# A change to a kernel

A Trainium2 kernel in raw Bass. Each change is traced through the code before it is run; then its result is given, and at the end why.

## The inputs

From the reference program:

~~~python
kernel_name = 'mk_pixart_seq_d2_seqx_r4_b3f794'
~~~

The reference program's inputs, by name, type and shape:

~~~text
x: float32 [2, 1024, 256]
cond_1024: float32 [2, 256]
ctx_1024: float32 [2, 154, 256]
L0_xcond_ln_gamma: float32 [256]
L0_xcond_ln_beta: float32 [256]
L0_xcond_Wq: float32 [256, 256]
L0_xcond_Wk: float32 [256, 256]
L0_xcond_Wv: float32 [256, 256]
L0_xcond_router_W: float32 [768, 3]
L0_xcond_router_b: float32 [3]
L0_xcond_e_w1: float32 [3, 768, 512]
L0_xcond_e_b1: float32 [3, 512]
L0_xcond_e_w2: float32 [3, 512, 256]
L0_xcond_e_b2: float32 [3, 256]
L0_xcond_gate_w1: float32 [768, 256]
L0_xcond_gate_b1: float32 [256]
L0_xcond_gate_w2: float32 [256, 256]
L0_xcond_gate_b2: float32 [256]
L0_xcond_out_w: float32 [256, 256]
L0_xcond_out_b: float32 [256]
L1_xcond_Wq: float32 [256, 256]
L1_xcond_bq: float32 [256]
L1_xcond_Wkv: float32 [256, 512]
L1_xcond_bkv: float32 [512]
L1_xcond_Wp: float32 [256, 256]
L1_xcond_bp: float32 [256]
L1_xcond_Wss_q: float32 [256, 512]
L1_xcond_bss_q: float32 [512]
L1_xcond_Wss_kv: float32 [256, 512]
L1_xcond_bss_kv: float32 [512]
~~~

## The kernel

This version passes the check below. Parts that the changes do not touch are left out, as marked.

~~~python
from contextlib import ExitStack
import concourse.bass as bass
from concourse import mybir
F32 = mybir.dt.float32
F32R = mybir.dt.float32r
ALU = mybir.AluOpType
ACT = mybir.ActivationFunctionType
AX = mybir.AxisListType
P = 128
BATCH, SEQ, D, CTX = 2, 1024, 256, 154
KC = D // P
TILE = 256
NSUB = TILE // P
TPB = SEQ // TILE
NT = BATCH * TPB
TAIL = CTX - P
EXPERTS, RH = 3, 512
ZCOLS = D + EXPERTS * RH
UCOLS = 256
NU = ZCOLS // UCOLS
HEADS, DH = 16, D // 16
PAIRS = HEADS // 2
GROUPS = HEADS // 4
STACK = 96
# ... lines 25 to 33 left out
MRING = 3
MODS = 4
LAST = NT - 1
# ... lines 37 to 41 left out
C_VEC = 151
# ... lines 43 to 45 left out
C_RW = C_VEC + 26
C_RB = C_RW + 18
# ... lines 48 to 52 left out
    row = np.arange(P)
# ... lines 54 to 69 left out
def packed(np, v):
    rows = lambda w: w.reshape(-1, P, w.shape[-1]).transpose(1, 0, 2)
    columns = lambda w: w.reshape(-1, P).T
# ... lines 73 to 92 left out
    proj = np.zeros((4, 32, GROUPS, D), np.float32)
# ... lines 94 to 108 left out
STEPS = {
    "tensor": {
# ... lines 111 to 119 left out
        "keyx": ["t"],
        "key": ["k", "v", "vt"],
        "bias2": ["m"],
# ... lines 123 to 129 stand in the diff
        "query": ["q"],
        "most": ["s"],
# ... lines 132 to 243 left out
LOOP = 2 * NU
AGAIN = TPB - 1
# ... lines 246 to 252 stand in the diff
    "score": (32, 32.1, 32.1, 32.7, 33.5, 33.7, 34.2, 34.3, 34.3, 35.4, 35.5, 35.6),
    "value": (33.88, 34.18, 35.92, 36.25), "raw": (35.5, 36.9), "sum": (35.3, 36.4), "sums": (38.1, 47.7),
    "out": (38.34, 56.69), "outl": (43.37, 97.85), "proj": 43.6, "last": (16, 59.3), "reload": 45.3, "init": 5.2,
}
PLAN_OF = {
    0: {
        "most": (21.92, 23.13, 24.17, 24.59, 25.33, 27.11, 27.44, 28.14), "qlow": 19.3, "query": 19.9, "qn": 17.5,
# ... lines 260 to 266 stand in the diff
    },
    5: {
        "value": (33.8, 34.8, 35.8, 36),
    },
    6: {
        "init": 6.5, "score": (30.5, 30.6, 30.6, 31.3, 31.4, 31.6, 31.9, 31.9, 31.9, 32.5, 32.6, 33),
        "raw": (34.4, 34.5), "proj": 47.7, "most": (21.9, 22, 24.8, 25.8, 26.5, 27.3, 27.4, 28), "ln": 0.9,
        "value": (31.83, 31.84, 34.15, 34.75), "norm": 1.79, "stack": (16.3, 16.7, 21.5, 21.9),
    },
    7: {
# ... lines 277 to 283 stand in the diff
SETUP = {
    "vw": (1.6, 3, 3.8, 4.5, 6.1, 7.7, 8.2), "vt": (0.8, 2, 2.9, 3.9, 7.1, 9.1, 10.7),
    "unit": (0.99, 2.23, 3.75, 4.08, 9.23, 9.4, 9.94), "w2": (7.4, 10.3, 11.1, 13, 14.2, 17.9), "norm": -0.3,
    "low": 1.7, "att": 2, "prob": 2.8, "route": 3.8, "logit": 4.75, "cb": 4.3, "bq": 12.2, "split": (8.74, 13.12),
    "keyn": (11.4, 12.5), "keyx": (12.4, 13.8), "key": (13.4, 17.8), "mod": (9.2, 9.6, 10.3, 10.6), "ck": 10.8,
# ... lines 289 to 295 stand in the diff
def schedule():
    table = []
    def place(slot, *keys):
        for key in keys:
            table.append((slot, key))
# ... lines 301 to 327 left out
    for t in range(NT):
        at = FIRST + LOOP * t
# ... lines 330 to 358 left out
        for h in range(parts_of(t)):
            for name in ("row", "dup", "sums", "out", "outl"):
                place(at + plan(t, name)[h], (name, t, h))
        place(at + plan(t, "proj"), ("proj" if t < LAST else "lead", t))
        if t == LAST:
            for i in range(2):
# ... lines 365 to 370 stand in the diff
    def delay(key):
        return delays.get(f"{key[0]}_last" if key[1] == LAST else key[0], delays.get(key[0], 0.0))
    placed = [(slot + delay(key), key) for slot, key in schedule()]
    placed.sort(key=lambda item: item[0])
# ... lines 375 to 388 left out
def build(nc, a, out):
    with ExitStack() as ctx:
# ... lines 391 to 395 left out
        O = psum("token_bank", [P, 512])
        H = psum("head_bank", [P, 512])
        S = psum("score_banks", [P, MRING, 512])
# ... lines 399 to 401 left out
        at = [(nc.sbuf_base + 63) // 64 * 64]
        def put(name, shape, dt=F32, offset=None):
            size = 4
            for n in shape[1:]:
                size *= n
            o = at[0] if offset is None else offset
            if offset is None:
                at[0] += (size + 31) // 32 * 32
            return nc.alloc_sbuf_tensor_at(name, shape, dt, offset=o)
        def run(start, parts):
            made = []
            for name, shape, dt in parts:
                made.append(put(name, shape, dt, offset=start))
                size = 4
                for n in shape[1:]:
                    size *= n
                start += (size + 31) // 32 * 32
            return made + [start]
        CN = put("constants", [P, NCONST])
        ident = CN[:, C_ID:C_ID + P]
        GAM, BET, BQ0, BK = (CN[:, C_VEC + i:C_VEC + i + KC] for i in (V_GAMMA, V_BETA, V_BQ, V_BK))
        CO = CN[:, C_VEC + V_COND:C_VEC + V_COND + BATCH * KC].rearrange("p (b k) -> p k b", k=KC)
        B2T = CN[:, C_VEC + V_B2:C_VEC + V_B2 + EXPERTS * KC].rearrange("p (e k) -> p k e", k=KC)
        BSS = CN[:, C_VEC + V_BSS:C_VEC + V_BSS + 8]
        RW = CN[:, C_RW:C_RW + 18].rearrange("p (k e) -> p k e", e=EXPERTS)
        RB = CN[:, C_RB:C_RB + EXPERTS]
# ... lines 428 to 438 left out
        WQh = put("query_w_high", [P, KC, D], F32R)
        WQl = put("query_w_low", [P, KC, D], F32R)
# ... lines 441 to 447 stand in the diff
        VA = [put(f"head_values{b}", [P, HEADS, 2 * DH]) for b in range(BATCH)]
        VT = [put(f"head_values_tail{b}", [P, HEADS, 2 * DH]) for b in range(BATCH)]
        CB = put("second_bias", [P, D], F32R)
        BSEL = put("bias_rows", [P, 2 + EXPERTS], F32R)
# ... lines 452 to 454 left out
        MOD = put("modulation", [P, 8, BATCH])
# ... lines 456 to 464 left out
        TC = put("condition_tanh", [P, KC, BATCH])
        ST2 = put("stats2", [P, 2, 6])
# ... lines 467 to 473 stand in the diff
        MX = put("head_maxima", [P, NSUB, HEADS])
        WSS = put("modulation_w_raw", [P, 2, KC, 2 * D], offset=at[0] + 2 * 4 * NSUB * D)
        X = put("tokens", [P, SLOTS, NSUB, D])
# ... lines 477 to 487 stand in the diff
        FW0, FW1, OW, used1 = run(keys1_at, [
            ("context_and_value_w", [P, KC * 160 + KC * D], F32), ("context_and_key_w", [P, KC * 160 + KC * D], F32),
            ("out_w_raw", [P, KC, D], F32)])
# ... lines 491 to 497 stand in the diff
        G = put("gate", [P, NSUB, D])
        high_at = at[0]
# ... lines 500 to 503 left out
        PTh = put("probs_T_high", [P, 2, TILE], F32R)
        PTl = put("probs_T_low", [P, 2, TILE], F32R)
        PTD = put("probs_T_tail", [P, 2, TILE], F32R)
        EB = put("exps", [P, NSUB, CTX], offset=at[0])
        xhat_at = at[0]
# ... lines 509 to 523 stand in the diff
            ("outs_low", [P, GROUPS, TILE], F32R)])
        SDL, AHL, ALL, _ = run(weights_at, [
# ... lines 526 to 541 left out
        NMS, SELT, SELB, after = run(weights_at + 2 * 4 * KC * ZCOLS + 4 * ZCOLS, [
            ("max_halves", [MROWS, 2, TILE], F32R), ("head_rows_of_tails", [MROWS, PAIRS // 2, P], F32R), ("head_rows", [MROWS, PAIRS], F32R)])
# ... lines 544 to 547 left out
        XH2, KX, K1, after = run(R1, [("x_hat2", [P, 2, D], F32), ("ctx_mod_T", [P, KC, 224], F32),
                                      ("keys1", [P, KC, KCOLS], F32)])
        keep = R1 + 3 * 4 * KC * TILE
        assert after <= keep
        KMH, KML, VTM, after = run(keep, [("keys1_high", [P, KC, 2, CTX], F32R), ("keys1_low", [P, KC, 2, CTX], F32R),
                                          ("tail_values", [P, D], F32)])
# ... lines 554 to 564 stand in the diff
        PP = put("pair_rows", [KROWS, 2, CTX], F32R)
        BX = put("expert_bias", [P, 2, D], offset=bias_at)
        BX3 = put("expert_bias3", [P, D], offset=columns_at)
        steps_of = {}
        def step_sem(engine, stage):
            made = sem(f"{engine}_{stage}")
# ... lines 571 to 577 stand in the diff
        (scalar_cv, scalar_ck, scalar_fold, scalar_gsplit, scalar_unit, scalar_vw, scalar_vt, scalar_w2,
         scalar_silu, scalar_split, scalar_keyx, scalar_bias2, scalar_norm, scalar_low, scalar_att,
# ... lines 580 to 591 left out
        vector_results = sem("vector_results")
# ... lines 593 to 620 left out
        def upto(semaphore, key, step):
            names = steps_of[id(semaphore)]
            return instance(key) * len(names) + names.index(step) + 1
        ring_of = ring_users()
        class Count:
            n = 0
            def one(self):
                self.n += 1
                return 1
# ... lines 630 to 676 left out
        def _(sp):
# ... lines 678 to 729 left out
            def pair_keys(key):
# ... lines 731 to 754 left out
            def row(key):
# ... lines 756 to 759 left out
                high, low, rows = row_source(t, h)
# ... lines 761 to 765 left out
            def unstack(key):
                sp.wait_ge(gpsimd_zero, upto(gpsimd_zero, key, "l1"))
                for r in range(GROUPS):
                    rows = slice(32 * r, 32 * r + 32)
# ... lines 770 to 774 left out
            def proj(key):
# ... lines 776 to 789 left out
                    sp.wait_ge(tensor_key, upto(tensor_key, ("key", 1), "vt"))
# ... lines 791 to 800 left out
        def _(act):
            def setup(key):
                act.dma_start(BR[:, :], a["hidden_bias"]).then_inc(hidden_bias_loaded, 16)
            def silu(key):
                act.wait_ge(small_loaded, 16)
                nc.scalar.activation(TC[:, :, :], CO[:, :, :], ACT.Tanh, scale=0.5).then_inc(scalar_silu, 1)
            def context_v(key):
                b = key[1]
# ... lines 809 to 815 stand in the diff
                act.wait_ge(tensor_ck, upto(tensor_ck, key, "k"))
                if b:
                    act.wait_ge(tensor_fold, upto(tensor_fold, ("fold", 0), "A"))
                nc.scalar.copy(KTT[:, :, 0:CTX], S[:, 1, 0:320].rearrange("p (k n) -> p k n", k=KC)[:, :, 0:CTX]).then_inc(scalar_ck, 1)
            def fold(key):
                b = key[1]
                act.wait_ge(tensor_fold, upto(tensor_fold, key, "A"))
                nc.scalar.mul(A[:, b, :, 0:CTX], S[:, 2, 0:320].rearrange("p (k n) -> p k n", k=KC)[:, :, 0:CTX],
                              float(D) ** -0.5).then_inc(scalar_fold, 1)
            def unit(key):
                u = key[1]
                act.wait_ge(unit_loaded[u % URING], 16 * (u // URING + 1))
                nc.scalar.copy(WNh[:, :, unit_columns(u)], U[:, u % URING, 0:KC, :]).then_inc(scalar_unit, 1)
            def gate_split(key):
                act.wait_ge(gate_w_loaded, 16)
                nc.scalar.copy(GWh[:, :, :], GWR[:, :, :]).then_inc(scalar_gsplit, 1)
# ... lines 832 to 854 left out
            def expert_bias(key):
# ... lines 856 to 863 left out
            def keyx(key):
# ... lines 865 to 869 left out
                for m in range(KC):
                    nc.scalar.activation(KX[:, m, 0:CTX], S[:, 0, 160 * m:160 * m + CTX], ACT.Identity,
                                         scale=MOD[:, 4 + m, b:b + 1], bias=MOD[:, 6 + m, b:b + 1])
                    nc.scalar.activation(KX[:, m, CTX:CTX + TAIL], S[:, 0, 160 * m + P:160 * m + CTX], ACT.Identity,
                                         scale=MOD[:, 4 + m, b:b + 1], bias=MOD[:, 6 + m, b:b + 1]).then_inc(scalar_keyx, 1)
            def norm(key):
# ... lines 876 to 882 left out
            def low(key):
# ... lines 884 to 888 left out
            def att(key):
                t = key[1]
                act.wait_ge(vector_att, upto(vector_att, key, "t"))
                for s in range(NSUB):
                    nc.scalar.activation(EB[:, s, :], H[:, 256 * s:256 * s + CTX], ACT.Exp, bias=SM0[:, 0, s:s + 1],
                                         accum_out=SM0[:, 1, s:s + 1]).then_inc(scalar_att, 1)
            def route(key):
# ... lines 896 to 901 left out
            def logit(key):
                t = key[1]
                act.wait_ge(vector_logit, upto(vector_logit, key, "s"))
                for s in range(NSUB):
                    last = nc.scalar.activation(PR[:, t % 2, s, :], LG[:, s, :], ACT.Exp, bias=RT[:, 0, s:s + 1],
                                                accum_out=RT[:, 1, s:s + 1])
                last.then_inc(scalar_logit, 1)
            def hidden(key):
# ... lines 910 to 918 left out
                nc.scalar.activation(TB[:, ring(t, u), :], Z[:, hidden_bank(t, u), :], ACT.Tanh, scale=0.5).then_inc(scalar_z, 1)
            def high(key):
# ... lines 921 to 925 left out
                nc.scalar.copy(SH[:, ring(t, u), :], TB[:, ring(t, u), :]).then_inc(scalar_h, 1)
            def gate(key):
                t = key[1]
                act.wait_ge(tensor_p, upto(tensor_p, ("p", t, 0), "p"))
                if t:
                    act.wait_ge(vector_res, upto(vector_res, ("res", t - 1), "u"))
                nc.scalar.activation(G[:, :, :], halves(O[:, :]), ACT.Tanh, scale=0.25).then_inc(scalar_gate, 1)
# ... lines 933 to 939 stand in the diff
                for s in range(NSUB):
                    last = nc.scalar.activation(XH1[:, s, :], X[:, t % SLOTS, s, :], ACT.Identity, scale=RS1[:, s:s + 1],
                                                bias=SF1[:, s:s + 1])
                last.then_inc(scalar_xhat, 1)
            def qx(key):
# ... lines 945 to 947 left out
                for m in range(KC):
                    nc.scalar.mul(XQh[:, m, :], H[:, TILE * m:TILE * m + TILE], MOD[:, m, b:b + 1]).then_inc(scalar_qx, 1)
            def query(key):
# ... lines 951 to 961 left out
            def row(key):
                t, h = key[1:]
                act.wait_ge(tensor_row, upto(tensor_row, key, "m"))
                high, _, rows = row_source(t, h)
# ... lines 966 to 973 left out
                    act.wait_ge(tensor_value, upto(tensor_value, ("value", t, (w - ERING) // 3), "v"))
                elif t == LAST:
                    act.wait_ge(tensor_value, upto(tensor_value, ("value", NEXT, GROUPS - 1), "v"))
                elif t:
                    act.wait_ge(tensor_proj, upto(tensor_proj, ("proj", t - 1), "o"))
# ... lines 979 to 982 left out
                act.wait_ge(tensor_value, upto(tensor_value, ("value", t, 2 * h + 1), "v"))
# ... lines 984 to 1001 left out
        def _(dve):
            v = nc.vector
            results = Count()
            def statistics(own_sem, key, chunks, stats, mean_var, source):
                for s, rows in chunks:
                    v.bn_stats(stats[0:rows, s, :], source(s)[0:rows, :]).then_inc(vector_results, results.one())
                dve.wait_ge(vector_results, results.n)
                for s, rows in chunks:
                    v.bn_aggr(mean_var[0:rows, s, :], stats[0:rows, s, :]).then_inc(vector_results, results.one())
                dve.wait_ge(vector_results, results.n)
                v.tensor_scalar(mean_var[:, :, 1], mean_var[:, :, 1], EPS, None, ALU.add).then_inc(own_sem, 1)
            tokens = [(s, P) for s in range(NSUB)]
            def split_low(dst, full, high):
                return v.tensor_tensor(dst, full, raw(high), ALU.subtract)
            def setup(key):
# ... lines 1017 to 1024 stand in the diff
                dve.wait_ge(vector_results, results.n)
                split_low(BRL[:, :], BR[:, :], BRH[:, :]).then_inc(vector_bias1, 1)
            def silu(key):
                dve.wait_ge(scalar_silu, upto(scalar_silu, key, "tc"))
                v.scalar_tensor_tensor(out=COT[:, :, :], in0=TC[:, :, :], scalar=1.0, in1=CO[:, :, :],
                                       op0=ALU.add, op1=ALU.mult).then_inc(vector_silu, 1)
            def groups(key):
                dve.wait_ge(small_loaded, 16)
                dve.wait_ge(vector_setup, upto(vector_setup, ("setup", 0), "fill"))
# ... lines 1034 to 1042 left out
            def mod(key):
# ... lines 1044 to 1047 left out
                v.scalar_tensor_tensor(out=MOD[:, m, :], in0=S[:, i % 2, 0:2 * BATCH].rearrange("p (m b) -> p m b", m=2),
                                       scalar=0.5, in1=BSS[:, m].unsqueeze(2).to_broadcast([P, 2, BATCH]),
                                       op0=ALU.mult, op1=ALU.add).then_inc(vector_mod, 1)
            def query_bias(key):
# ... lines 1052 to 1055 left out
                v.tensor_tensor(BQ[:, :, :], S[:, 1, 0:KC * BATCH].rearrange("p (f b) -> p f b", f=KC),
                                BQ0[:, :].unsqueeze(2).to_broadcast([P, KC, BATCH]), ALU.add).then_inc(vector_bq, 1)
            def fold(key):
                b = key[1]
# ... lines 1060 to 1075 stand in the diff
                split_low(VWl[:, unit_columns(u)], w_bank(b, u), VWh[:, unit_columns(u)]).then_inc(vector_vw, 1)
            def context_tail(key):
                u = key[1]
                rows = slice(STACK, STACK + 2)
# ... lines 1080 to 1086 left out
            def w2(key):
                u = key[1]
                dve.wait_ge(scalar_w2, upto(scalar_w2, key, "h"))
                v.scalar_tensor_tensor(out=W2l[:, 2 * (u - 1):2 * u, :], in0=halves(V0[:, :]), scalar=0.25,
                                       in1=raw(W2h[:, 2 * (u - 1):2 * u, :]), op0=ALU.mult, op1=ALU.subtract).then_inc(vector_w2, 1)
# ... lines 1092 to 1110 left out
            def pair_keys(key):
# ... lines 1112 to 1150 left out
            def ln(key):
# ... lines 1152 to 1154 left out
            def att(key):
# ... lines 1156 to 1158 left out
                if t == 0:
                    dve.wait_ge(vector_fold, upto(vector_fold, ("fold", 0), "RC"))
                bank = halves(H[:, :])
                v.tensor_reduce(SM0[:, 0, :], bank[:, :, 0:CTX], AX.X, ALU.max, negate=True)
                v.tensor_tensor(LG[:, :, :], bank[:, :, CTX:CTX + EXPERTS],
                                RC[:, b, :].unsqueeze(1).to_broadcast([P, NSUB, EXPERTS]), ALU.add).then_inc(vector_att, 1)
            def prob(key):
                t = key[1]
                dve.wait_ge(scalar_att, upto(scalar_att, ("att", t), "e1"))
                v.reciprocal(SM0[:, 2, :], SM0[:, 1, :]).then_inc(vector_prob, 1)
            def route(key):
                t = key[1]
                dve.wait_ge(scalar_route, upto(scalar_route, key, "pd"))
                split_low(PTl[:, t % 2, :], H[:, 0:TILE], PTh[:, t % 2, :]).then_inc(vector_route, 1)
# ... lines 1173 to 1184 stand in the diff
                v.reciprocal(RT[:, 2, :], RT[:, 1, :]).then_inc(vector_results, results.one())
                dve.wait_ge(vector_results, results.n)
                for s in range(NSUB):
                    last = v.tensor_scalar(PR[:, t % 2, s, :], PR[:, t % 2, s, :], RT[:, 2, s:s + 1], None, ALU.mult)
                last.then_inc(vector_logit, 1)
            def hidden(key):
                t, u = key[1:]
                dve.wait_ge(scalar_z, upto(scalar_z, key, "t"))
                v.scalar_tensor_tensor(out=TB[:, ring(t, u), :], in0=TB[:, ring(t, u), :], scalar=1.0,
                                       in1=Z[:, hidden_bank(t, u), :], op0=ALU.add, op1=ALU.mult).then_inc(vector_z, 1)
            def init(key):
                t = key[1]
                dve.wait_ge(scalar_bias2, upto(scalar_bias2, ("bias2", 1), "b"))
                dve.wait_ge(vector_logit, upto(vector_logit, ("logit", t), "prob"))
                dve.wait_ge(vector_res, upto(vector_res, ("res", t - 1), "x"))
# ... lines 1200 to 1212 left out
            def evac(key):
# ... lines 1214 to 1221 left out
                for s in range(NSUB):
                    bank, p = O[:, D * s:D * s + D], PR[:, t % 2, s, j - 1:j]
# ... lines 1224 to 1229 left out
            def res(key):
# ... lines 1231 to 1253 left out
            def query(key):
# ... lines 1255 to 1267 left out
            def row(key):
                t, h = key[1:]
                high, low, rows = row_source(t, h)
# ... lines 1271 to 1273 left out
            def sums(key):
# ... lines 1275 to 1285 left out
            def outs(key):
                t, h = key[1:]
                g = groups_of(t, h)
                spread, _, _, twice = out_tiles(t)
# ... lines 1290 to 1295 left out
            def outs_low(key):
                t, h = key[1:]
                g = groups_of(t, h)
                _, high, both, twice = out_tiles(t)
# ... lines 1300 to 1307 left out
            def proj(key):
# ... lines 1309 to 1320 left out
        def _(pool):
# ... lines 1322 to 1347 left out
            def keyn(key):
# ... lines 1349 to 1351 left out
                if b:
                    pool.wait_ge(tensor_keyx, upto(tensor_keyx, ("keyx", b - 1), "t"))
# ... lines 1354 to 1361 left out
            def ln(key):
# ... lines 1363 to 1365 left out
            def zeros(key):
                p = nc.gpsimd
# ... lines 1368 to 1375 stand in the diff
            def select(key):
                pool.wait_ge(tensor_z, upto(tensor_z, ("z", LAST, NU - 1), "z"))
# ... lines 1378 to 1385 left out
            def low(key):
                t = key[1]
                pool.wait_ge(scalar_low, upto(scalar_low, key, "n"))
                nc.gpsimd.tensor_tensor(NXl[:, t % 2, :, :], NXf[:, :, :], raw(NXh[:, t % 2, :, :]), ALU.subtract).then_inc(gpsimd_low, 1)
# ... lines 1390 to 1397 left out
            def norm(key):
                t = key[1]
# ... lines 1400 to 1405 stand in the diff
                    last = nc.gpsimd.tensor_scalar(XH0[:, s, :], X[:, t % SLOTS, s, :], MV0[:, s, 0:1], RS0[:, s:s + 1],
                                                   ALU.subtract, ALU.mult)
                last.then_inc(gpsimd_norm, 1)
            def prob(key):
                t = key[1]
                pool.wait_ge(vector_prob, upto(vector_prob, key, "r"))
                if t:
                    pool.wait_ge(tensor_prob, upto(tensor_prob, ("prob", t - 1), "p"))
                else:
                    pool.wait_ge(vector_setup, upto(vector_setup, ("setup", 0), "fill"))
                scale = SM0[:, 2, :].unsqueeze(2)
                nc.gpsimd.tensor_tensor(PB[:, :, 0:P], EB[:, :, 0:P], scale.to_broadcast([P, NSUB, P]), ALU.mult)
                nc.gpsimd.tensor_tensor(PB[:, :, P:P + STACK].rearrange("p s (j n) -> p s j n", j=3)[:, :, :, 0:TAIL],
                                        EB[:, :, P:CTX].unsqueeze(2).to_broadcast([P, NSUB, 3, TAIL]),
                                        scale.unsqueeze(3).to_broadcast([P, NSUB, 3, TAIL]), ALU.mult).then_inc(gpsimd_prob, 1)
# ... lines 1421 to 1429 left out
            def sums(key):
# ... lines 1431 to 1449 left out
        def _(pe):
            mm = nc.tensor.matmul
# ... lines 1452 to 1456 left out
            def plain(out_, pairs):
                for i, (l, r) in enumerate(pairs):
                    last = mm(out_, l, r, start=(i == 0), stop=(i == len(pairs) - 1))
                return last
# ... lines 1461 to 1473 left out
            def context_k(key):
# ... lines 1475 to 1479 left out
                context_part(S[:, 1, :], b, 1).then_inc(tensor_ck, 1)
            def fold(key):
# ... lines 1482 to 1487 left out
                for m in range(KC):
                    last = plain(S[:, 2, 160 * m:160 * m + CTX],
                                 [(SCW[2][:, k, P * m:P * m + P], KTT[:, k, 0:CTX]) for k in range(KC)])
# ... lines 1491 to 1501 stand in the diff
                    pe.wait_ge(again_loaded[u % 2], 16 * (u // 2 + 1))
                    ring_free(key)
                    slices = WS[:, u % 2, :, :]
                else:
# ... lines 1506 to 1508 left out
                    elif u == 1:
                        pe.wait_ge(vector_fold, upto(vector_fold, ("fold", 0), "RC"))
# ... lines 1511 to 1513 left out
                plain(w_bank(b, u), [(VTT[b][:, k, :], slices[:, k, :]) for k in range(KC)]).then_inc(tensor_vw, 1)
# ... lines 1515 to 1570 left out
            def keyx(key):
# ... lines 1572 to 1581 left out
            def pair_keys(key):
# ... lines 1583 to 1594 left out
                plain(S[:, 2, 0:D], [(KX[:, k, 0:P], WKV[:, k, D:2 * D]) for k in range(KC)]).then_inc(tensor_key, 1)
                plain(S[:, 2, D:2 * D], [(KX[:, k, LAST_TAIL:LAST_TAIL + P], WKV[:, k, D:2 * D]) for k in range(KC)]).then_inc(tensor_key, 1)
            def expert_bias(key):
                i = key[1]
                if i:
                    pe.wait_ge(scalar_bias2, upto(scalar_bias2, ("bias2", 0), "b"))
                else:
                    pe.wait_ge(vector_w2, upto(vector_w2, ("w2", NU - 1), "l"))
                for j in range(2 - i):
                    e = 1 + 2 * i + j
                    last = mm(V0[:, D * j:D * j + D], BSEL[:, e:e + 1].to_broadcast([P, P]), CB[:, :], start=True, stop=True)
                last.then_inc(tensor_bias2, 1)
            def norm(key):
# ... lines 1608 to 1614 stand in the diff
                last.then_inc(tensor_norm, 1)
            def att(key):
                t = key[1]
                b = t // TPB
                pe.wait_ge(scalar_norm, upto(scalar_norm, ("norm", t), "n1"))
                if t >= 2:
                    pe.wait_ge(vector_query, upto(vector_query, ("query", t - 2), "q1"))
                if t % TPB == 0:
                    pe.wait_ge(vector_fold, upto(vector_fold, ("fold", b), "RC"))
                    pe.wait_ge(scalar_fold, upto(scalar_fold, ("fold", b), "A"))
# ... lines 1625 to 1628 left out
            def prob(key):
                t = key[1]
                pe.wait_ge(gpsimd_prob, upto(gpsimd_prob, key, "p"))
                for s in range(NSUB):
# ... lines 1633 to 1649 stand in the diff
                for m in range(KC):
                    exact(half, (WNh[:, m, c], WNl[:, m, c]), (NXh[:, t % 2, m, :], NXl[:, t % 2, m, :]), m == 0, False)
                b = t // TPB
                exact(half, (VWh[:, c], VWl[:, c]), (PTh[:, t % 2, :], PTl[:, t % 2, :]), False, False)
                return mm(half, VWD[0:BROWS, b, c], PTD[0:BROWS, t % 2, :], start=False, stop=True)
            def hidden_first(key):
                t, u = key[1:]
                g = NU * t + u
                if u == 0:
                    pe.wait_ge(gpsimd_low, upto(gpsimd_low, ("low", t), "n"))
                    pe.wait_ge(vector_route, upto(vector_route, ("route", t), "dl"))
# ... lines 1661 to 1677 left out
            def second(key):
# ... lines 1679 to 1695 left out
                for i in range(2):
                    wh, wl = (GWh[:, i, :], GWl[:, i, :]) if u == 0 else (W2h[:, 2 * (u - 1) + i, :], W2l[:, 2 * (u - 1) + i, :])
                    for s in range(NSUB):
                        c = slice(TILE * i + P * s, TILE * i + P * s + P)
                        bank = O[:, D * s:D * s + D]
# ... lines 1701 to 1705 left out
            def qx(key):
                t = key[1]
                pe.wait_ge(scalar_xhat, upto(scalar_xhat, ("xhat", t), "xh"))
# ... lines 1709 to 1715 stand in the diff
                    for s in range(NSUB):
                        last = pe.transpose(H[:, TILE * m + P * s:TILE * m + P * s + P], XH1[:, s, P * m:P * m + P], ident)
                last.then_inc(tensor_qx, 1)
            def query(key):
# ... lines 1720 to 1742 left out
            def most(key):
# ... lines 1744 to 1756 left out
                bank = S[:, ring_of[key][0], 0:2 * CTX]
                if t == LAST:
                    r, f = divmod(c, 2)
                    columns = slice(P * s, P * s + P)
# ... lines 1761 to 1764 left out
            def row(key):
                t, h = key[1:]
                rows = row_source(t, h)[2]
# ... lines 1768 to 1772 left out
            def score(key):
# ... lines 1774 to 1784 left out
                for j in range(2):
# ... lines 1786 to 1788 left out
                    bank = S[:, ring_of[key][0], TILE * j:TILE * j + TILE]
# ... lines 1790 to 1797 left out
            def value(key):
# ... lines 1799 to 1827 left out
            def proj(key):
# ... lines 1829 to 1848 left out
            def fill(key):
                if key[1] == 0:
                    pe.wait_ge(vector_evac, upto(vector_evac, ("evac", LAST, EXPERTS), "o"))
# ... lines 1852 to 1858 stand in the diff
                if key[0] in parts:
                    parts[key[0]](key)
# ... lines 1861 to 1866 left out
    for name, value in packed(np, inputs).items():
# ... lines 1868 to 1873 left out
~~~

## The check

Each version is built for the chip and then run in the instruction-level simulator with its race detector on. The run must end, and the outputs must be finite and agree with the reference within bounds. A version can fail by a data race, a semaphore race, a deadlock, NaN or inf, wrong values, a read of memory that it has not written, or a refusal by the build. The simulator fills memory that was never written with NaN and refuses most reads of bytes that still belong to an earlier tile. The race detector takes semaphore waits and drains, with what follows from them, as order. Queue order serves between TensorE's matmuls and transposes, except in the row-tile case below; on another engine it does not order a compute instruction's write after an earlier compute instruction's read, whatever the distance. It also counts as data races, when nothing orders them, two engines on one PSUM bank and 32-partition quadrant, reads included; two matmuls from different row tiles of one tiling mode into one bank and quadrant; and two Pool instructions in which different Q7 cores both read or both write the same 16 partitions, the cores being counted from each operand's start partition. A wait on an engine's compute instruction covers its earlier compute instructions. Most reads of SBUF or PSUM bytes last written under another tensor's name are refused, padding included.

## Change 1, to the kernel above

~~~diff
--- before.py
+++ after.py
@@ -123,7 +123,7 @@
         "norm": ["t"],
         "att": ["s"],
         "prob": ["p"],
-        "logit": ["l"],
+        "rows": ["r"],
         "z": ["z"],
         "p": ["p"],
         "qx": ["t"],
@@ -246,7 +246,7 @@
 FIRST = 5
 PLAN = {
     "dup": (37.2, 49.2), "za": -0.4, "step": 1.99, "z": 0.38, "h": 1.5, "p": 3.3, "again": -6.4, "vw": -38.8,
-    "ln": 0.2, "norm": 1.6, "low": 6.6, "att": 7.9, "prob": 9.1, "route": 12.3, "logit": 14.4, "res": 17.4,
+    "ln": 0.2, "norm": 1.6, "low": 6.6, "att": 7.9, "prob": 9.1, "route": 12.3, "rows": 13.4, "logit": 12.8, "res": 17.4,
     "qn": 18.4, "shift": 18.5, "xhat": 19.3, "qx": 19.54, "qlow": 20.1, "query": 20.7,
     "most": (22.11, 22.29, 23.89, 24.92, 26.01, 26.34, 27.35, 28.05), "row": (29.2, 30.6),
     "stack": (15.3, 16.8, 20.9, 23.1),
@@ -260,7 +260,7 @@
         "h": 1.3, "qx": 18.7, "xhat": 18.2,
     },
     1: {
-        "logit": 15.4, "z": 0.62,
+        "z": 0.62,
     },
     3: {
         "vw": 0.9,
@@ -277,7 +277,7 @@
         "route": 13.2, "most": (19.2, 19.2, 19.3, 19.4, 19.4, 19.6, 20.3, 20.5), "init": 5.6, "sums": (28.4, 36),
         "za": -0.73, "score": (22.06, 22.59, 22.73, 23.07, 23.16, 23.16, 23.63, 23.73, 24.03, 24.23, 24.34, 24.54),
         "outl": (33.4, 33.8), "row": (19.96, 21.53), "h": 1.2, "p": 3.5, "last": (39.5, 39.7), "query": 18.06,
-        "xhat": 17.7, "ln": 0.5, "value": (23.2, 23.5, 24.7, 25.8), "proj": 38, "logit": 14.9, "out": (27.3, 33.2),
+        "xhat": 17.7, "ln": 0.5, "value": (23.2, 23.5, 24.7, 25.8), "proj": 38, "logit": 13.2, "out": (27.3, 33.2),
         "raw": (23.1, 28.7), "qlow": 18, "qx": 17.62, "dup": (24.9, 28.7), "step": 1.96,
     },
 }
@@ -289,7 +289,7 @@
     "fold": (0.6, 12), "late": (6.6, 14.9), "ln": -6.8, "silu": -0, "group": 1.1, "gsplit": 5.6, "setup2": -12,
     "bias1": -7.9,
     "fill": (120.23, 120.27, 120.77, 120.82, 121.09, 121.76, 121.98, 127.05, 127.63, 128.86, 129.54, 129.71, 131.45, 131.47),
-    "sel": 114.7, "unstack": 105, "bias2": (26.4, 26.7), "zero": 102.7,
+    "sel": 114.7, "unstack": 105, "bias2": (26.4, 26.7), "zero": 103.2,
 }
 def parts_of(t):
     return 2 if t == LAST else 1
@@ -365,6 +365,7 @@
                 place(at + plan(t, "last")[i], ("last", i))
         elif t + SLOTS < NT:
             place(at + plan(t, "reload"), ("reload", t))
+    place(FIRST + LOOP * AGAIN + PLAN["rows"], ("rows", 0))
     return table
 def order(engine):
     delays = DELAY[engine]
@@ -441,7 +442,6 @@
         WPh = put("proj_w_high", [P, GROUPS, D], F32R)
         WPl = put("proj_w_low", [P, GROUPS, D], F32R)
         A = put("score_w", [P, BATCH, KC, CTX + EXPERTS])
-        VRC = put("router_context", [P, BATCH, 2, 8], F32R)
         RC = put("router_const", [P, BATCH, EXPERTS])
         keys_at = at[0]
         KS = [put(f"pair_keys{b}", [KROWS, PAIRS, 2, CTX], F32R) for b in range(BATCH)]
@@ -467,7 +467,7 @@
         MV2 = put("mean_var2", [P, 2, 2])
         RS2 = put("rstd2", [P, 2])
         SM0 = put("softmax_small", [P, 3, NSUB])
-        VRF = put("router_context_full", [P, 2, 4])
+        at[0] += 32
         LG = put("router_logits", [P, NSUB, EXPERTS])
         PR = put("router_probs", [P, 2, NSUB, EXPERTS])
         RT = put("router_small", [P, 3, NSUB])
@@ -477,11 +477,10 @@
         slices_at = at[0]
         WKV = put("kv_w_raw", [P, KC, 2 * D], offset=at[0])
         WS = put("w_slice", [P, 2, KC, UCOLS])
-        VTT1 = put("values_T1", [P, KC, P])
-        LT = [put(f"tail_rows{b}", [P, KC, 32]) for b in range(BATCH)]
-        SCW2, KTT, VTT0, OB, used0 = run(keys_at, [
+        VL1 = put("values_T1", [P, KC, P + 32])
+        SCW2, KTT, VL0, OB, used0 = run(keys_at, [
             ("query_score_w_raw", [P, KC, D], F32), ("keys_T", [P, KC, 160], F32),
-            ("values_T0", [P, KC, P], F32),
+            ("values_T0", [P, KC, P + 32], F32),
             ("out_b_row", [P, D], F32)])
         keys1_at = keys_at + 4 * PAIRS * 2 * CTX
         assert used0 <= keys1_at
@@ -491,7 +490,10 @@
         assert used1 <= keys1_at + 4 * PAIRS * 2 * CTX
         CXT = [part[:, 0:KC * 160].rearrange("p (k n) -> p k n", k=KC) for part in (FW0, FW1)]
         SCW = [part[:, KC * 160:].rearrange("p (k n) -> p k n", k=KC) for part in (FW0, FW1)] + [SCW2]
-        VTT = (VTT0, VTT1)
+        VL = (VL0, VL1)
+        VTT = [part[:, :, 0:P] for part in VL]
+        LT = [part[:, :, P:P + 32] for part in VL]
+        at[0] += 256
         hidden_at = at[0]
         TB = put("hidden", [P, 2, 512])
         ACC = put("expert_sum", [P, NSUB, D])
@@ -509,15 +511,17 @@
         XH0 = put("x_hat0", [P, NSUB, D])
         NXf = put("normed", [P, KC, TILE])
         PB = put("probs", [P, NSUB, P + STACK])
+        TERMS = put("router_terms", [P, NSUB, EXPERTS, CTX], offset=xhat_at)
         GWR, CBF, CBH, _ = run(hidden_at, [("gate_out_raw", [P, KC, D], F32), ("second_bias_full", [P, D], F32),
                                            ("second_bias_high", [P, D], F32R)])
         BR, BRH, BRL, _ = run(high_at, [("hidden_bias", [ZCOLS // BCOLS, BCOLS], F32), ("hidden_bias_high", [ZCOLS // BCOLS, BCOLS], F32R),
                                         ("hidden_bias_low", [ZCOLS // BCOLS, BCOLS], F32R)])
         R1 = at[0]
-        QH, XQh, XQl, QS, E, RAW, SUM, end1 = run(R1, [
+        QH, XQh, XQl, QS, E, RAW, end1 = run(R1, [
             ("queries_high", [P, KC, TILE], F32R), ("query_in_high", [P, KC, TILE], F32R), ("query_in_low", [P, KC, TILE], F32R),
             ("query_stack", [KROWS, PAIRS, TILE], F32R), ("exp_ring", [P, ERING, 512], F32),
-            ("outs_and_sums", [P, GROUPS, TILE], F32), ("sums", [P, TILE], F32)])
+            ("outs_and_sums", [P, GROUPS, TILE], F32)])
+        XH1 = put("x_hat1", [P, NSUB, D], offset=R1 + 2 * 4 * KC * TILE)
         exps_at = R1 + 3 * 4 * KC * TILE + 4 * PAIRS * TILE
         SD, AH, AL, outs_at = run(exps_at, [
             ("sums_spread", [P, GROUPS, TILE], F32), ("outs_high", [P, GROUPS, TILE], F32R),
@@ -554,11 +558,12 @@
         assert after <= exps_at
         WPR = put("proj_w_raw", [P, GROUPS, D], offset=exps_at)
         at[0] = max(end1, end2)
+        VR = put("router_rows", [P, EXPERTS, CTX])
         setup_at = at[0]
         CXL = put("context_tokens", [P, BATCH, 2, D])
         QL = put("queries_low", [P, KC, TILE], F32R, offset=at[0])
         WQR = put("query_w_raw", [P, KC, D])
-        XH1, NMH, NML, _ = run(setup_at, [("x_hat1", [P, NSUB, D], F32), ("max_high", [HEADS, TILE], F32R),
+        SUM, NMH, NML, _ = run(setup_at, [("sums", [P, TILE], F32), ("max_high", [HEADS, TILE], F32R),
                                           ("max_low", [HEADS, TILE], F32R)])
         bias_at = at[0]
         BV = put("value_bias_row", [P, D])
@@ -571,7 +576,7 @@
             steps_of[id(made)] = STEPS[engine][stage]
             return made
         (tensor_cv, tensor_ck, tensor_fold, tensor_vw, tensor_vt, tensor_w2, tensor_cb, tensor_mod, tensor_bq,
-         tensor_keyx, tensor_key, tensor_bias2, tensor_norm, tensor_att, tensor_prob, tensor_logit, tensor_z,
+         tensor_keyx, tensor_key, tensor_bias2, tensor_norm, tensor_att, tensor_prob, tensor_rows, tensor_z,
          tensor_p, tensor_qx, tensor_query, tensor_most, tensor_row, tensor_score, tensor_value, tensor_proj,
          tensor_last) = (
             step_sem("tensor", s) for s in STEPS["tensor"])
@@ -809,7 +814,7 @@
                 act.wait_ge(tensor_cv, upto(tensor_cv, key, "v"))
                 act.wait_ge(vector_setup, upto(vector_setup, ("setup", 0), "fill"))
                 columns = context_bank(b)[:, 0:320].rearrange("p (k n) -> p k n", k=KC)
-                nc.scalar.copy(VTT[b][:, :, :], columns[:, :, 0:P]).then_inc(scalar_cv, 1)
+                nc.scalar.copy(VTT[b], columns[:, :, 0:P]).then_inc(scalar_cv, 1)
                 nc.scalar.copy(LT[b][:, :, 0:TAIL], columns[:, :, P:CTX]).then_inc(scalar_cv, 1)
             def context_k(key):
                 b = key[1]
@@ -933,7 +938,9 @@
             def x_hat(key):
                 t = key[1]
                 act.wait_ge(vector_qn, upto(vector_qn, ("qn", t), "shift"))
-                if t == 0:
+                if t:
+                    act.wait_ge(tensor_query, upto(tensor_query, ("query", t - 1), "q"))
+                else:
                     act.wait_ge(gpsimd_keyn, upto(gpsimd_keyn, ("keyn", 1), "xh"))
                     act.wait_ge(vector_key, upto(vector_key, ("key", 1), "kl"))
                     act.wait_ge(gpsimd_split, upto(gpsimd_split, ("split", 1), "l"))
@@ -1017,8 +1024,8 @@
                 v.memset(PB[:, :, :], 0.0).then_inc(vector_setup, 1)
                 v.memset(HALF[:, :], -0.5)
                 for b in range(BATCH):
-                    v.memset(LT[b][:, :, :], 0.0)
-                v.memset(VRF[:, :, :], 0.0).then_inc(vector_setup, 1)
+                    last = v.memset(LT[b], 0.0)
+                last.then_inc(vector_setup, 1)
             def hidden_bias(key):
                 dve.wait_ge(hidden_bias_loaded, 16)
                 v.tensor_copy(BRH[:, :], BR[:, :]).then_inc(vector_results, results.one())
@@ -1060,16 +1067,12 @@
                 if b == 0:
                     dve.wait_ge(small_loaded, 16)
                     dve.wait_ge(vector_setup, upto(vector_setup, ("setup", 0), "fill"))
-                v.tensor_copy(A[:, b, :, CTX:CTX + EXPERTS], RW[:, 0:KC, :])
+                last = v.tensor_copy(A[:, b, :, CTX:CTX + EXPERTS], RW[:, 0:KC, :])
                 dve.wait_ge(tensor_fold, upto(tensor_fold, key, "VR"))
-                v.tensor_copy(VRF[:, 0, 0:EXPERTS], S[:, 0, 0:EXPERTS])
-                v.tensor_copy(VRF[0:STACK, 1, 0:EXPERTS], S[0:STACK, 0, 4:4 + EXPERTS]).then_inc(vector_results, results.one())
-                dve.wait_ge(vector_results, results.n)
-                v.tensor_copy(VRC[:, b, :, 0:4], VRF[:, :, :]).then_inc(vector_results, results.one())
-                dve.wait_ge(vector_results, results.n)
-                split_low(VRC[:, b, 0, 4:8], VRF[:, 0, :], VRC[:, b, 0, 0:4])
-                split_low(VRC[64:STACK, b, 1, 0:4], VRF[64:STACK, 1, :], VRC[64:STACK, b, 1, 0:4]).then_inc(vector_fold, 1)
-                v.tensor_tensor(RC[:, b, :], S[:, 0, 8:8 + EXPERTS], RB[:, :], ALU.add).then_inc(vector_fold, 1)
+                if b == 0:
+                    last = v.tensor_copy(VR[:, :, :], S[:, 0, 0:EXPERTS * CTX].rearrange("p (e n) -> p e n", e=EXPERTS))
+                last.then_inc(vector_fold, 1)
+                v.tensor_tensor(RC[:, b, :], S[:, 0, 480:480 + EXPERTS], RB[:, :], ALU.add).then_inc(vector_fold, 1)
             def context_w(key):
                 b, u = key[1:]
                 dve.wait_ge(scalar_vw, upto(scalar_vw, key, "h"))
@@ -1173,12 +1176,22 @@
                 split_low(PTD[32:64, t % 2, :], H[32:64, TILE:2 * TILE], PTD[32:64, t % 2, :]).then_inc(vector_route, 1)
             def logit(key):
                 t = key[1]
-                dve.wait_ge(tensor_logit, upto(tensor_logit, key, "l"))
+                dve.wait_ge(gpsimd_prob, upto(gpsimd_prob, ("prob", t), "p"))
                 dve.wait_ge(vector_att, upto(vector_att, ("att", t), "t"))
-                parts_of = H[:, 0:8 * NSUB].rearrange("p (s i e) -> p i s e", i=2, e=4)
-                v.tensor_tensor(LG[:, :, :], LG[:, :, :], parts_of[:, 1, :, 0:EXPERTS], ALU.add).then_inc(vector_results, results.one())
-                dve.wait_ge(vector_results, results.n)
-                v.tensor_tensor(LG[:, :, :], LG[:, :, :], parts_of[:, 0, :, 0:EXPERTS], ALU.add).then_inc(vector_logit, 1)
+                dve.wait_ge(gpsimd_low, upto(gpsimd_low, ("low", t), "n"))
+                if t == 0:
+                    dve.wait_ge(vector_fold, upto(vector_fold, ("fold", 0), "VR"))
+                elif t == TPB:
+                    dve.wait_ge(tensor_rows, upto(tensor_rows, ("rows", 0), "r"))
+                    v.tensor_copy(VR[:, :, :], H[:, 0:EXPERTS * CTX].rearrange("p (e n) -> p e n", e=EXPERTS)).then_inc(
+                        vector_results, results.one())
+                    dve.wait_ge(vector_results, results.n)
+                for s in range(NSUB):
+                    for e in range(EXPERTS):
+                        last = v.tensor_tensor_reduce(out=TERMS[:, s, e, :], in0=PB[:, s, 0:CTX], in1=VR[:, e, :], scale=1.0,
+                                                      scalar=LG[:, s, e:e + 1], op0=ALU.mult, op1=ALU.add,
+                                                      accum_out=LG[:, s, e:e + 1])
+                last.then_inc(vector_logit, 1)
                 dve.wait_ge(vector_logit, upto(vector_logit, key, "l"))
                 v.tensor_reduce(RT[:, 0, :], LG[:, :, :], AX.X, ALU.max, negate=True).then_inc(vector_logit, 1)
                 dve.wait_ge(scalar_logit, upto(scalar_logit, key, "ex"))
@@ -1368,8 +1381,10 @@
                 pool.wait_ge(tensor_score, upto(tensor_score, ("score", TPB - 1, SCORES - 1), "s"))
                 p.memset(raw(LKH[:, :, :, :]), 0.0).then_inc(gpsimd_zero, 1)
                 pool.wait_ge(tensor_vw, upto(tensor_vw, ("vw", 1, NU - 1), "m"))
+                pool.wait_ge(tensor_rows, upto(tensor_rows, ("rows", 0), "r"))
                 p.memset(raw(LKL[0][:, :, :]), 0.0).then_inc(gpsimd_zero, 1)
                 pool.wait_ge(tensor_prob, upto(tensor_prob, ("prob", LAST), "p"))
+                pool.wait_ge(vector_logit, upto(vector_logit, ("logit", LAST), "l"))
                 pool.wait_ge(tensor_att, upto(tensor_att, ("att", LAST), "s"))
                 pool.wait_ge(gpsimd_low, upto(gpsimd_low, ("low", LAST), "n"))
                 p.memset(raw(LKL[1][:, :, :]), 0.0).then_inc(gpsimd_zero, 1)
@@ -1400,6 +1415,7 @@
                 pool.wait_ge(gpsimd_ln, upto(gpsimd_ln, ("ln", t), "rstd"))
                 if t:
                     pool.wait_ge(gpsimd_prob, upto(gpsimd_prob, ("prob", t - 1), "p"))
+                    pool.wait_ge(vector_logit, upto(vector_logit, ("logit", t - 1), "l"))
                 else:
                     pool.wait_ge(x_loaded[0], 16)
                 for s in range(NSUB):
@@ -1491,11 +1507,18 @@
                 last.then_inc(tensor_fold, 1)
                 pe.wait_ge(small_loaded, 16)
                 pe.wait_ge(scalar_cv, upto(scalar_cv, ("cv", b), "lt"))
-                plain(S[:, 0, 0:EXPERTS], [(VTT[b][:, k, :], RW[:, KC + k, :]) for k in range(KC)])
-                for j in range(3):
-                    plain(S[32 * j:32 * j + 32, 0, 4:4 + EXPERTS], [(LT[b][:, k, :], RW[:, KC + k, :]) for k in range(KC)])
-                plain(S[:, 0, 8:8 + EXPERTS], [(CO[:, k, b:b + 1].to_broadcast([P, P]), RW[:, 2 * KC + k, :])
-                                               for k in range(KC)]).then_inc(tensor_fold, 1)
+                if b == 0:
+                    router_rows(S[:, 0, :], b)
+                plain(S[:, 0, 480:480 + EXPERTS], [(CO[:, k, b:b + 1].to_broadcast([P, P]), RW[:, 2 * KC + k, :])
+                                                   for k in range(KC)]).then_inc(tensor_fold, 1)
+            def router_rows(bank, b):
+                for e in range(EXPERTS):
+                    last = plain(bank[:, CTX * e:CTX * e + CTX],
+                                 [(RW[:, KC + k, e:e + 1].to_broadcast([P, P]), VL[b][:, k, 0:CTX]) for k in range(KC)])
+                return last
+            def rows_again(key):
+                pe.wait_ge(vector_route, upto(vector_route, ("route", TPB), "dl"))
+                router_rows(H[:, :], 1).then_inc(tensor_rows, 1)
             def context_w(key):
                 b, u = key[1:]
                 if b:
@@ -1608,7 +1631,9 @@
                 t = key[1]
                 pe.wait_ge(gpsimd_norm, upto(gpsimd_norm, key, "xh"))
                 if t:
-                    pe.wait_ge(vector_logit, upto(vector_logit, ("logit", t - 1), "l"))
+                    pe.wait_ge(vector_route, upto(vector_route, ("route", t - 1), "dl"))
+                    if t == TPB + 1:
+                        pe.wait_ge(vector_logit, upto(vector_logit, ("logit", TPB), "l"))
                 for m in range(KC):
                     for s in range(NSUB):
                         last = pe.transpose(H[:, TILE * m + P * s:TILE * m + P * s + P], XH0[:, s, P * m:P * m + P], ident)
@@ -1633,17 +1658,6 @@
                     pe.transpose(H[:, P * s:P * s + P], PB[:, s, 0:P], ident)
                     last = pe.transpose(H[0:STACK, TILE + P * s:TILE + P * s + P], PB[:, s, P:P + STACK], ident)
                 last.then_inc(tensor_prob, 1)
-            def logit(key):
-                t = key[1]
-                b = t // TPB
-                pe.wait_ge(vector_route, upto(vector_route, ("route", t), "dl"))
-                for s in range(NSUB):
-                    c = slice(P * s, P * s + P)
-                    mm(H[:, 8 * s:8 * s + 8], PTh[:, t % 2, c], VRC[:, b, 0, :], start=(s == 0), stop=False, skip_group_check=True)
-                    mm(H[:, 8 * s:8 * s + 4], PTl[:, t % 2, c], VRC[:, b, 0, 0:4], start=False, stop=False, skip_group_check=True)
-                    last = mm(H[:, 8 * s:8 * s + 4], PTD[0:STACK, t % 2, c], VRC[0:STACK, b, 1, 0:4], start=False, stop=True,
-                              skip_group_check=True)
-                last.then_inc(tensor_logit, 1)
             def hidden_half(t, u, i):
                 c = slice(UCOLS * u + P * i, UCOLS * u + P * i + P)
                 half = Z[:, hidden_bank(t, u), TILE * i:TILE * i + TILE]
@@ -1709,7 +1723,7 @@
                 if t + 2 < NT:
                     pe.wait_ge(scalar_norm, upto(scalar_norm, ("norm", t + 2), "n1"))
                 elif t + 1 < NT:
-                    pe.wait_ge(vector_logit, upto(vector_logit, ("logit", t + 1), "l"))
+                    pe.wait_ge(vector_route, upto(vector_route, ("route", t + 1), "dl"))
                 else:
                     pe.wait_ge(vector_query, upto(vector_query, ("query", t - 1), "q1"))
                 for m in range(KC):
@@ -1852,7 +1866,7 @@
                 for _ in range(4):
                     mm(O[:, 0:TILE], WPh[:, 0, 0:P], WPh[:, 0, :], start=True, stop=True)
             parts = {"warm": warm_up, "fill": fill, "cv": context_v, "ck": context_k, "fold": fold, "vw": context_w, "vt": context_tail, "w2": w2, "cb": bias_out, "mod": mod, "bq": query_bias,
-                     "keyx": keyx, "key": pair_keys, "bias2": expert_bias, "norm": norm, "att": att, "prob": prob, "logit": logit,
+                     "keyx": keyx, "key": pair_keys, "bias2": expert_bias, "norm": norm, "att": att, "prob": prob, "rows": rows_again,
                      "za": hidden_first, "z": hidden, "p": second, "qx": qx, "query": query, "most": most, "row": row,
                      "score": score, "value": value, "proj": proj, "lead": lead, "last": last_proj}
             for key in order("tensor"):
~~~

### Trace

1. Hunks in order.
- STEPS: tensor "logit" becomes "rows", one step "r".
- PLAN and SETUP: "rows" 13.4 added, "logit" 14.4 to 12.8 (tile 7: 13.2, tile 1 override gone), "zero" 103.2.
- schedule: one ("rows", 0) at FIRST + LOOP*AGAIN + 13.4.
- SBUF: VRC and VRF go, with a 32 B hole for VRF. VTT and LT become views of VL0 and VL1. TERMS lies at xhat_at, XH1 moves over XQl, SUM moves to setup_at, VR is new.
- ACT: `VTT[b]` is used as a view, and x_hat gains a wait on tensor_query(t-1).
- DVE: setup, fold and logit are rewritten.
- Pool: zeros and norm gain waits.
- PE: fold builds rows, rows_again is new, logit goes, norm and qx wait on vector_route.

2. Placement of rows. NU = 1792/256 = 7, LOOP = 14, AGAIN = 3, so rows sits at 5+42+13.4 = 60.4. It waits for `("route", TPB)`, tile 4. If route(4) were at 5+56+12.3 = 73.3, PE would block ahead of prob(4). Does it?

3. The passing constants answer. SETUP has its own "norm", "att", "prob", "route" and "logit" for tile 0. Pool "zero" at 102.7 waited for gpsimd_low(7), which is on its own queue; a low(7) at 5+98+6.6 = 109.6 would have hung. `init` (5.2) waits for logit "prob" on its own DVE queue, and logit was at 14.4. The front of tile t therefore runs in loop t-1. Then prob(4) is 56.1, route(4) 59.3, logit(4) 59.8 and rows 60.4. The feared cycle is absent.

4. Blocking at tile 4. DVE logit(4) waits for tensor_rows = 1 and PE rows waits for vector_route(4) "dl". With nominal slots route precedes logit on DVE. Meanwhile ACT logit waits for DVE "s". PE work shortly before 60.4 includes z(3,6) near 59.3, p(3,5) near 60.25 and the `most` of tile 2, pair 6, at 33+27.35 = 60.35. With MRING = 3, that last one needs a bank released by a DVE reader some three users back, about 59.0 to 59.3, still before 59.8. The margin is small, and the DELAY tables and the ring order are left out. The printed slots give no cycle.

5. H bank. Rows writes H columns 0:462 after route(4), whose low parts are the last reads of prob(4)'s transposes; scalar_route precedes vector_route. DVE copies VR from H after the tensor_rows wait. The next PE writer, norm(5), has `t == TPB + 1` and waits for vector_logit(4) "l", which covers the copy. For other tiles logit no longer reads H, so `vector_route(t-1)` suffices. qx(6) waits for route(7), the last H reader before it.

6. Row matmuls. lhsT is `RW[:, KC + k, e:e + 1].to_broadcast([P, P])`, and rhs is VL 0:154; both are fp32 in SBUF. Columns reach 462, inside 512, and the constant sits at 480:483. Each start clears the bank's written bits, as the Trainium skill's PSUM page states, but every earlier group is already stopped and its data stays. The step ends without harm.

7. VL contents. DVE zeroes columns 128:160. ACT, after "fill", writes 0:128 and 128:154 and increments scalar_cv "lt" last; PE waits for "lt". All 154 columns hold data under the VL name. VL1 must live to slot 60: values_T1 already had to for vw(1,u), and `zeros` now waits for tensor_rows before LKL[0]. The former tail bytes are now also long-lived; tiles laid by offset in left-out lines cannot be checked.

8. VL0 now holds LT0 in the keys0 range. Sum: 2048+1280+1280+1024 = 5632, below 9856. LT0 is read through vt(6), slot 10.7. Key writers follow tensor_key(0), at 13.4 on the same PE queue, whose wait covers the earlier reads. VL1 takes 1280 plus the 256 B hole, the old 1536.

9. fold on DVE. b=0 increments on the VR copy, then on RC. b=1 increments on the A copy, then RC: `last` is the A copy although a wait was issued between. Counts are two per key, from one engine. Step name "VR" for vector_fold is in left-out lines; the two increments fit two names. RC reads 480:483 after tensor_fold "VR".

10. TERMS: 2*3*154*4 = 3696 B, over EB, XH0 (2048) and part of NXf (2048), ending before PB at +4096. EB's reader is Pool prob(t), waited for. XH0's reader, PE norm(t), comes before scalar_norm, which feeds NXf and so low(t), waited for. NXf is read by PE att(t), before vector_att(t), waited for, and by Pool low(t). Next writers: Pool norm(t+1) waits for vector_logit(t) "l"; ACT writes NXf after that transpose; ACT writes EB after DVE att(t+1), which stands after logit(t).

11. PB 0:154 is probabilities 0:128 plus the first tail copy 128:154, so the product with VR is the same sum as before. LG starts as the A part plus RC from att. Scalar and accum_out are the same cell, read first and written last; each pair (s, e) is disjoint, and "l" is waited for before the max. Could Pool prob(t+1) overwrite PB early? It waits for vector_prob(t+1), later on DVE than logit(t). That holds.

12. VR rewritten in logit(4) after DVE reads in logit(3): queue order alone is no order for that write. Logit(3) itself contains `dve.wait_ge(vector_logit, ... "l")`, which orders it. The copy to its readers goes through vector_results.

13. LG: att(t+1) overwrites after ACT exp(t). DVE logit waits for scalar_logit "ex" before finishing, so exp has read.

14. XH1 at R1+4096 equals XQl (QH 2048 + XQh 2048), size 2048. x_hat(t) waits for tensor_query(t-1), the reader of XQl. XQl(t) comes from H after PE qx(t) has read XH1. At t = 0 the bytes hold keys1 (from +3840). x_hat waits for vector_key(1) "kl" and gpsimd_split(1); a low part is the expected last read of keys1, although its lines are left out.

15. SUM at setup_at (1024 B), NMH and NML behind it, all within the 4096 B of CXL. sums(0) near slot 43 follows x_hat(0), hence keyn(1), through query, score and value. XH1 is no longer there to collide.

16. Space: VR adds 1856 B; SUM gives back up to 1024 and VRC 128. Growth is below 2 KiB and the total cannot be formed. Pool's zeros at 103.2 wait for DVE logit(7) at 102.2, itself fed by Pool stages already passed.

17. Weighing: no fault is established. The remaining risks are a tight queue cycle at tile 4 (D), left-out overlays of VL1 or keys1 (B or G) and a builder refusal (H). The riskiest new access is the TERMS write over EB, XH0 and NXf; `dve.wait_ge(gpsimd_low, ...)` with gpsimd_prob and vector_att closes it before, and Pool norm's wait on "l" after. The forecast is a pass.

Verdict before the run: it passes the check (chance of passing: 70 in 100).

### Result

The version passed the check. It also gave the right result on a Trainium2 chip.

## Why change 1 passed

A near version failed with a data race:

~~~text
RaceCondition: Single-core race (core 0)
WRITE(exps_116) without proper synchronization with prior op WRITE(exps_116) which is DVE instruction #57, but this WRITE is only synchronized with DVE instructions through #55.
[cut]
~~~

From that version to this one (the hunks that bear on the fault; 5 others are left out):

~~~diff
--- before.py
+++ after.py
@@ -512,4 +512,5 @@
         NXf = put("normed", [P, KC, TILE])
         PB = put("probs", [P, NSUB, P + STACK])
+        TERMS = put("router_terms", [P, NSUB, EXPERTS, CTX], offset=xhat_at)
         GWR, CBF, CBH, _ = run(hidden_at, [("gate_out_raw", [P, KC, D], F32), ("second_bias_full", [P, D], F32),
                                            ("second_bias_high", [P, D], F32R)])
@@ -1178,4 +1179,5 @@
                 dve.wait_ge(gpsimd_prob, upto(gpsimd_prob, ("prob", t), "p"))
                 dve.wait_ge(vector_att, upto(vector_att, ("att", t), "t"))
+                dve.wait_ge(gpsimd_low, upto(gpsimd_low, ("low", t), "n"))
                 if t == 0:
                     dve.wait_ge(vector_fold, upto(vector_fold, ("fold", 0), "VR"))
@@ -1187,5 +1189,5 @@
                 for s in range(NSUB):
                     for e in range(EXPERTS):
-                        last = v.tensor_tensor_reduce(out=EB[:, s, :], in0=PB[:, s, 0:CTX], in1=VR[:, e, :], scale=1.0,
+                        last = v.tensor_tensor_reduce(out=TERMS[:, s, e, :], in0=PB[:, s, 0:CTX], in1=VR[:, e, :], scale=1.0,
                                                       scalar=LG[:, s, e:e + 1], op0=ALU.mult, op1=ALU.add,
                                                       accum_out=LG[:, s, e:e + 1])
~~~

The easiest place to break was the product output of `tensor_tensor_reduce`. Six run per tile with no wait between them. With `out=TERMS[:, s, e, :]` each of the six (s, e) pairs owns 154 × 4 = 616 bytes, 3696 in all, so no two outputs share a byte. Each LG cell also belongs to one pair.

The near version wrote `out=EB[:, s, :]`, so the three values of e hit the same bytes. Its message names WRITE(exps_116) after DVE instruction #57, with order reaching only #55. Most likely these are two consecutive e trips of one s; the message does not print the later instruction. The deciding rule comes from that message: queue order on DVE does not order a second write to the same bytes.

TERMS lies at `xhat_at`, over EB, XH0 and the first 1648 bytes of NXf, and ends 400 bytes before PB. The added `dve.wait_ge(gpsimd_low, ...)` covers Pool's read of NXf before the overwrite. What would happen without that wait was not run.

The trace in hindsight. Step 10 sized TERMS and closed its overlay against EB, XH0 and NXf. Step 11 came closest to the deciding fact with "each pair (s, e) is disjoint", but said it of the LG cells and never asked whether two product outputs share bytes. The real risk was thus only partly closed. The recount agrees: 3696, 5632, 1280 + 256 = 1536, rows at 60.4, logit(7) at 102.2. Steps 4, 7 and 14 rested on left-out lines. The result settles their doubts for this checker: no cycle at tile 4, no bad overlay of values_T1 or keys1, and no build refusal as step 17 feared.

To carry over. When a loop adds DVE instructions whose full output is only scratch beside an accumulator, check that each trip writes its own bytes or waits, then check the readers of whatever the larger scratch overlays.
